# A change to a kernel

A Trainium2 kernel in Tile. Each change is traced through the code before it is run; then its result is given, and at the end why.

## The inputs

From the reference program:

~~~python
kernel_name = 'mk_decoder_postln_d4_seqx_r8_5ed7bc'
~~~

The reference program's inputs, by name, type and shape:

~~~text
x: float32 [16, 256, 128]
ctx_1024: float32 [16, 64, 128]
mask_BxS2_bk0: bool [16, 64]
mask_BxS_bk0: bool [16, 256]
mask_Bx1x1xS2_ff0: float32 [16, 1, 1, 64]
L0_attn_W_f: float32 [128, 128]
L0_attn_b_f: float32 [128]
L0_attn_W_i: float32 [128, 128]
L0_attn_b_i: float32 [128]
L0_attn_W_h: float32 [128, 128]
L0_attn_b_h: float32 [128]
L0_xattn_Wq: float32 [128, 128]
L0_xattn_Wkv: float32 [256, 128]
L0_xattn_Wout: float32 [128, 128]
L0_xattn_bout: float32 [128]
L0_ffn_clip_x: float32 [1]
L0_ffn_clip_down: float32 [1]
L0_ffn_w_gate: float32 [352, 128]
L0_ffn_w_up: float32 [352, 128]
L0_ffn_w_down: float32 [128, 352]
L1_attn_Wq: float32 [128, 128]
L1_attn_bq: float32 [128]
L1_attn_Wk: float32 [128, 128]
L1_attn_bk: float32 [128]
L1_attn_Wv: float32 [128, 128]
L1_attn_bv: float32 [128]
L1_attn_Wo: float32 [128, 128]
L1_attn_bo: float32 [128]
L1_xattn_Wq: float32 [128, 1024]
L1_xattn_Wkv: float32 [128, 2048]
L1_xattn_Wout: float32 [1024, 128]
L1_xattn_bout: float32 [128]
L1_ffn_gate_w: float32 [8, 128]
L1_ffn_ln_w: float32 [128]
L1_ffn_ln_b: float32 [128]
L1_ffn_fc1s: float32 [8, 512, 128]
L1_ffn_b1s: float32 [8, 512]
L1_ffn_fc2s: float32 [8, 128, 512]
L1_ffn_b2s: float32 [8, 128]
L2_attn_in_proj: float32 [128, 64]
L2_attn_out_proj: float32 [64, 128]
L2_attn_frequencies: float32 [64]
L2_attn_decays: float32 [64]
L2_attn_ss_W: float32 [128, 128]
L2_attn_ss_b: float32 [128]
L2_attn_gate_W: float32 [128, 128]
L2_attn_gate_b: float32 [128]
L2_attn_fin_W: float32 [128, 128]
L2_attn_fin_b: float32 [128]
L2_xattn_Wq: float32 [128, 128]
L2_xattn_bq: float32 [128]
L2_xattn_Wk: float32 [128, 128]
L2_xattn_bk: float32 [128]
L2_xattn_Wv: float32 [128, 128]
L2_xattn_bv: float32 [128]
L2_xattn_Wo: float32 [128, 128]
L2_xattn_bo: float32 [128]
L2_ffn_rhs: float32 [128, 128]
L3_attn_Wq: float32 [128, 128]
L3_attn_bq: float32 [128]
L3_attn_Wk: float32 [128, 128]
L3_attn_bk: float32 [128]
L3_attn_Wv: float32 [128, 256]
L3_attn_bv: float32 [256]
L3_attn_Wg: float32 [128, 256]
L3_attn_bg: float32 [256]
L3_attn_Wo: float32 [256, 128]
L3_attn_bo: float32 [128]
L3_xattn_cq_w: float32 [128, 128]
L3_xattn_cq_b: float32 [128]
L3_xattn_ck_w: float32 [128, 128]
L3_xattn_ck_b: float32 [128]
L3_xattn_cv_w: float32 [128, 128]
L3_xattn_cv_b: float32 [128]
L3_xattn_co_w: float32 [128, 128]
L3_xattn_co_b: float32 [128]
L3_xattn_co_g: float32 [128]
L3_xattn_co_be: float32 [128]
L3_xattn_sq_w: float32 [128, 128]
L3_xattn_sq_b: float32 [128]
L3_xattn_sk_w: float32 [128, 128]
L3_xattn_sk_b: float32 [128]
L3_xattn_sv_w: float32 [128, 128]
L3_xattn_sv_b: float32 [128]
L3_xattn_so_w: float32 [128, 128]
L3_xattn_so_b: float32 [128]
L3_xattn_so_g: float32 [128]
L3_xattn_so_be: float32 [128]
L3_xattn_fi_w: float32 [128, 512]
L3_xattn_fi_b: float32 [512]
L3_xattn_fo_w: float32 [512, 128]
L3_xattn_fo_b: float32 [128]
L3_xattn_fo_g: float32 [128]
L3_xattn_fo_be: float32 [128]
L3_ffn_w1_w: float32 [512, 128]
L3_ffn_w1_s: float32 [512]
L3_ffn_w2_w: float32 [512, 128]
L3_ffn_w2_s: float32 [512]
L3_ffn_h1_w: float32 [512, 512]
L3_ffn_h1_s: float32 [512]
L3_ffn_h2_w: float32 [512, 512]
L3_ffn_h2_s: float32 [512]
L3_ffn_w3_w: float32 [128, 512]
L3_ffn_w3_s: float32 [128]
~~~

## The kernel

This version passes the check below. Parts that the changes do not touch are left out, as marked.

~~~python
import math
from contextlib import ExitStack, contextmanager
import numpy as np
import concourse.bass as bass
import concourse.tile as tile
from concourse import bass_isa, mybir
from concourse.masks import make_identity
from concourse._compat import with_exitstack
FP = mybir.dt.float32
BF = mybir.dt.bfloat16
I32 = mybir.dt.int32
U8 = mybir.dt.uint8
# ... lines 13 to 15 left out
B, S, D, SC = 16, 256, 128, 64
NT = B * S
NTI = NT // 128
NG = NT // 512
H = 16
EPS = 1e-5
MAGIC = 12582912.0
def _t(a):
    return np.ascontiguousarray(a.T)
def _rows(a):
    k, n = a.shape
    return np.ascontiguousarray(a.reshape(k // 128, 128, n).transpose(1, 0, 2)).reshape(128, -1)
def _col(v):
    return np.ascontiguousarray(v.reshape(-1, 128).T)
def _swap(a):
    return np.ascontiguousarray(a.reshape(a.shape[0], -1, 2)[:, :, ::-1]).reshape(a.shape)
def _pack(parts):
# ... lines 33 to 36 left out
    return np.ascontiguousarray(np.concatenate([a for _, a in parts], axis=1)), at
def _pack_rows(parts):
# ... lines 39 to 42 left out
    return np.ascontiguousarray(np.concatenate([a.reshape(1, -1) for _, a in parts], axis=1)), at
def _constants():
    p = np.arange(128)
    hm = (p[:, None] // 8 == np.arange(H)[None, :]).astype(np.float32)
    dm = (p[:, None] // 16 == np.arange(8)[None, :]).astype(np.float32)
    hm4 = (p[:, None] // 8 % 4 == np.arange(4)[None, :]).astype(np.float32)
    col = np.arange(32)
    on2 = np.stack([col[None, :] // 8 == 2 * u + p[:, None] // 64 for u in range(2)], 1).astype(np.float32)
    on4 = np.broadcast_to((np.arange(32)[None, :] // 8 == np.arange(4)[:, None]).reshape(1, 128), (128, 128)).astype(np.float32)
    tri = (p[:, None] <= p[None, :]).astype(np.float32)
    ones = np.ones((128, 128), np.float32)
    n = 512
    f = np.arange(256) + 0.5
    t = np.arange(256)
    th = 2.0 * np.pi * np.outer(t, f) / n
    fwd = np.concatenate([np.cos(th), np.sin(th)], axis=1).astype(np.float32)
    inv = (np.concatenate([np.cos(th).T, np.sin(th).T], axis=0) * (2.0 / n)).astype(np.float32)
    kd = D // H
    lin = np.linspace(0.0, 1.0, kd // 2, dtype=np.float32)
    angle = np.repeat((np.float32(1.0) / np.float32(10000.0) ** lin).astype(np.float32), 2)
    idx = np.arange(S, dtype=np.float32)
    arg = (idx[:, None] * angle[None, :]).astype(np.float32).astype(np.float64)
    sin, cos = np.sin(arg), np.cos(arg)
    dec = np.log(1.0 - 2.0 ** (-5.0 - np.arange(H)))
    grow = np.exp(dec[:, None] * np.arange(S)[None, :])
    norm = np.sqrt(np.cumsum(grow, axis=1))
    sgn = np.tile(np.array([-1.0, 1.0]), kd // 2)
    qs, ks = grow / norm, (1.0 / grow) * kd ** -0.5
    tab = []
    for sc in (qs, ks):
        tab.append((sc[:, None, :] * cos.T[None, :, :]).reshape(128, S))
        tab.append((sc[:, None, :] * (sin * sgn).T[None, :, :]).reshape(128, S))
    ret = np.concatenate(tab, axis=1).astype(np.float32)
    seg = np.arange(4)
    dist = np.abs(seg[:, None] - seg[None, :])
    wseg = np.where((dist > 0) & (dist <= 2), 0.25, 0.0)
    q32 = np.arange(32)
    a64, n16 = p // 64, p % 64 // 16
    sd = np.stack([(q32[None, :] < 16) & (q32[None, :] == (8 * u + 4 * a64 + n16)[:, None]) for u in range(2)], 1)
    so = np.stack([(q32[None, :] >= 16) & (q32[None, :] % 4 == (2 * u + a64)[:, None]) for u in range(2)], 1)
    wq = np.where((p % 32 < 16)[:, None], wseg[p % 4][:, np.arange(S) // 64], 1.0)
    rd = np.stack([(p % 32)[:, None] == (8 * u + 4 * a64 + n16)[None, :] for u in range(2)], 1)
# ... lines 85 to 90 stand in the diff
    dft = [("fwd", _rows(fwd)), ("inv", _rows(inv))]
    small = [("hm", hm), ("dm", dm), ("hm4", hm4), ("on4", on4), ("on2", on2.reshape(128, 64)), ("tri", tri), ("ones", ones), ("slot", slot), ("jcol", jcol)]
    x2 = np.arange(256)
    gm = (x2[None, :] == 120 + p[:, None] // 16) / 16.0
# ... lines 95 to 101 stand in the diff
        if cols:
            arrays["w_" + name], at["w_" + name] = _pack(cols)
        if rows:
            arrays["r_" + name], at["r_" + name] = _pack_rows(rows)
    arrays["x"] = np.ascontiguousarray(x["x"]).reshape(NT, D)
    arrays["ctx"] = np.ascontiguousarray(x["ctx_1024"]).reshape(B * SC, D)
    qm = np.ascontiguousarray(x["mask_BxS_bk0"])
    km = np.ascontiguousarray(x["mask_BxS2_bk0"])
# ... lines 110 to 116 stand in the diff
    add("a0", [("f", _t(w["W_f"])), ("i", _t(w["W_i"])), ("h", _t(w["W_h"])),
               ("bf", _col(w["b_f"])), ("bi", _col(w["b_i"])), ("bh", _col(w["b_h"]))])
    w = g("L0_xattn_")
    add("x0", [("q", _t(w["Wq"])), ("k", _t(w["Wkv"][:128])), ("v", _t(w["Wkv"][128:])), ("o", _t(w["Wout"]))],
        [("bo", w["bout"])])
    w = g("L0_ffn_")
    pad = lambda a: np.concatenate([a, np.zeros((32, 128), a.dtype)], axis=0)
    add("f0", [("g", _rows(pad(w["w_gate"]))), ("u", _rows(pad(w["w_up"]))),
               ("d", np.ascontiguousarray(pad(w["w_down"].T).T))],
        [("cx", w["clip_x"]), ("cd", w["clip_down"])])
    w = g("L1_attn_")
    add("a1", [("q", w["Wq"]), ("k", w["Wk"]), ("v", w["Wv"]), ("o", w["Wo"]),
# ... lines 129 to 135 stand in the diff
        [("b2", w["b2s"])])
    fc1 = w["fc1s"].transpose(0, 2, 1)
    fc2 = w["fc2s"].transpose(0, 2, 1).reshape(8, 4, 128, 128).transpose(0, 2, 1, 3).reshape(8, 128, 512)
    arrays["moe"] = np.ascontiguousarray(np.concatenate([fc1, fc2], axis=2))
    w = g("L2_attn_")
    arrays["p64"] = np.ascontiguousarray(np.concatenate(
        [w["in_proj"].T, w["out_proj"], w["frequencies"].reshape(64, 1), w["decays"].reshape(64, 1)], axis=1))
    add("a2", [("s", _t(w["ss_W"])), ("g", _t(w["gate_W"])), ("o", _t(w["fin_W"])),
               ("bs", _col(w["ss_b"])), ("bg", _col(w["gate_b"]))] + dft,
        [("bo", w["fin_b"])])
    w = g("L2_xattn_")
    add("x2", [("q", _t(w["Wq"])), ("k", _t(w["Wk"])), ("v", _t(w["Wv"])), ("o", _t(w["Wo"])),
               ("bq", _col(w["bq"])), ("bk", _col(w["bk"]))], [("bv", w["bv"]), ("bo", w["bo"])])
    add("f2", [("w", np.ascontiguousarray(x["L2_ffn_rhs"]))])
    w = g("L3_attn_")
    sw = lambda v: _swap(v.reshape(1, -1)).reshape(-1)
    add("a3", [("q", w["Wq"]), ("qs", _swap(w["Wq"])), ("k", w["Wk"]), ("ks", _swap(w["Wk"])),
               ("v", w["Wv"]), ("g", w["Wg"]), ("o", _rows(w["Wo"])),
               ("bq", _col(w["bq"])), ("bqs", _col(sw(w["bq"]))), ("bk", _col(w["bk"])), ("bks", _col(sw(w["bk"]))),
               ("bg", _col(w["bg"]))] + ret,
        [("bv", w["bv"]), ("bo", w["bo"])])
    w = g("L3_xattn_")
    mk = np.ascontiguousarray(x["mask_Bx1x1xS2_ff0"]).reshape(B, SC)
    add("x3", [(n, w[n + "_w"]) for n in ("cq", "ck", "cv", "co", "sq", "sk", "sv", "so", "fi")]
        + [("fo", _rows(w["fo_w"]))]
# ... lines 161 to 165 left out
    add("f3", [("w1", _t(w["w1_w"])), ("w2", _t(w["w2_w"])), ("h1", _rows(_t(w["h1_w"]))),
               ("h2", _rows(_t(w["h2_w"]))), ("w3", _rows(_t(w["w3_w"])))]
        + [(n, _col(w[n])) for n in ("w1_s", "w2_s", "h1_s", "h2_s")], [("w3_s", w["w3_s"])])
    return arrays, at
class Net:
    def __init__(self, ctx, tc, ins, at):
        self.tc, self.nc, self.ins, self.at = tc, tc.nc, ins, at
        pool = lambda n, b, **k: ctx.enter_context(tc.tile_pool(name=n, bufs=b, **k))
# ... lines 174 to 180 left out
        self.xT = self.cp.tile([128, NT], FP, name="xT")
# ... lines 182 to 189 left out
    def nm(self, s):
        self.uid += 1
        return f"{s}_{self.uid}"
    @contextmanager
    def layer(self, name):
        pool = self.tc.tile_pool
        with pool(name=name, bufs=1) as self.lp, pool(name=name + "w", bufs=2) as self.wk:
            yield
    @contextmanager
    def banks(self, **tags):
        with ExitStack() as st:
            pool = lambda t, n: st.enter_context(
                self.tc.tile_pool(name=self.nm(t), bufs=n, space=bass.MemoryType.PSUM))
            self.ps = {t: (pool(t, n), k) for t, (n, k) in tags.items()}
            yield
    def common(self):
        return self.banks(ps1=(4, 1), ps2=(2, 2))
    def bank(self, tag, shape=None):
        pool, k = self.ps[tag]
        return pool.tile(list(shape or (128, 512 * k)), FP, tag=tag, name=self.nm(tag))
    def p1(self, shape=(128, 512), dt=FP):
        return self.ps["ps1"][0].tile(list(shape), dt, tag="ps1", name=self.nm("ps1"))
    def p2(self, shape=(128, 1024), dt=FP):
        return self.ps["ps2"][0].tile(list(shape), dt, tag="ps2", name=self.nm("ps2"))
    @contextmanager
    def in_order(self):
        self.last = []
        yield
        self.last = None
    def put(self, ins):
        if self.last is not None:
            for before in self.last:
                self.tc.add_manual_dep(ins.ins, before.ins.name, mybir.DependencyInfo(
                    mybir.DependencyClass.NoSync, mybir.DependencyReason.DATA), reason="in_order")
            self.last = [ins]
    def work(self, tag, shape, dt=FP, bufs=None):
        k = {} if bufs is None else {"bufs": bufs}
        return self.wk.tile(list(shape), dt, tag=tag, name=self.nm(tag), **k)
    def small(self, tag, shape, dt=FP, bufs=None):
        k = {} if bufs is None else {"bufs": bufs}
        return self.sm.tile(list(shape), dt, tag=tag, name=self.nm(tag), **k)
    def weights(self, name):
        nc, out = self.nc, {}
        if "w_" + name in self.ins:
            src = self.ins["w_" + name]
            big = src.shape[1] > 2500
            t = self.wp.tile(list(src.shape), FP, tag="big" if big else "w", bufs=1 if big else 2, name=self.nm("w_" + name))
            nc.sync.dma_start(out=t, in_=src)
            out.update({k: t[:, o:o + m] for k, (o, m) in self.at["w_" + name].items()})
        if "r_" + name in self.ins:
            src = self.ins["r_" + name]
            t = self.wp.tile([128, src.shape[1]], FP, tag="r", name=self.nm("r_" + name))
            nc.sync.dma_start(out=t, in_=src.broadcast_to([128, src.shape[1]]))
            out.update({"r_" + k: t[:, o:o + m] for k, (o, m) in self.at["r_" + name].items()})
        return out
    def mm(self, out, lhsT, rhs, start=True, stop=True):
        self.put(self.nc.tensor.matmul(out=out, lhsT=lhsT, rhs=rhs, start=start, stop=stop))
    def part(self, out, lhsT, rhs, start, stop):
        self.put(self.nc.tensor.matmul(out=out, lhsT=lhsT, rhs=rhs, start=start, stop=stop, skip_group_check=True))
    def tr(self, out, in_, ident=None):
        self.put(self.nc.tensor.transpose(out, in_, self.ident if ident is None else ident))
    def load_x(self):
        nc = self.nc
        src = self.ins["x"].rearrange("(t p) d -> p t d", p=128)
        for g in range(NG):
            nc.sync.dma_start(out=self.xt[:, 4 * g:4 * g + 4, :], in_=src[:, 4 * g:4 * g + 4, :])
            self.transposed(g)
    def transposed(self, g):
        ps = self.bank("m" if "m" in self.ps else "ps1")
        for j in range(4):
            self.tr(ps[:, 128 * j:128 * j + 128], self.xt[:, 4 * g + j, :])
        self.nc.scalar.copy(self.xT[:, 512 * g:512 * g + 512], ps)
    def load_ctx(self):
        nc = self.nc
        self.ctx2 = self.cp.tile([128, B, 2, SC], FP, name="ctx2")
        src = self.ins["ctx"].rearrange("(t p) d -> p t d", p=128)
        raw = self.work("lin", [128, 8, 128], bufs=1)
        nc.scalar.dma_start(out=raw, in_=src)
        for g in range(2):
            ps = self.p1()
            for j in range(4):
                self.tr(ps[:, 128 * j:128 * j + 128], raw[:, 4 * g + j, :])
            v = ps.rearrange("p (b k) -> p b k", k=SC)
            nc.scalar.copy(self.ctx2[:, 8 * g:8 * g + 8, 0, :], v)
            nc.vector.tensor_copy(self.ctx2[:, 8 * g:8 * g + 8, 1, :], v)
# ... lines 275 to 296 left out
    def biased(self, g, row):
        t = self.work("xb", [128, 4, D])
        self.nc.gpsimd.tensor_tensor(t, self.xt[:, 4 * g:4 * g + 4, :],
                                     row.unsqueeze(1).broadcast_to([128, 4, D]), ALU.add)
        return t
    def tail(self, g, y, res=None, transpose=True):
        nc = self.nc
        cur = self.xt[:, 4 * g:4 * g + 4, :]
        r = self.work("r", [128, 4, D], bufs=3)
        nc.vector.tensor_tensor(r, y, cur if res is None else res, ALU.add)
        self.norm(r, cur)
        if transpose:
            self.transposed(g)
# ... lines 310 to 314 left out
        for ps, n in ((pf, "f"), (pi, "i"), (ph, "h")):
# ... lines 316 to 336 left out
def cross_attention(s, wq, wk, wv, wo, bq, bk, bv, finish, mask=None):
    nc = s.nc
    kT = s.lp.tile([128, B * SC], FP, name=s.nm("kT"))
    vxs = [s.lp.tile([128, 4, 4, 96], FP, name=s.nm("vx")) for _ in range(2)]
# ... lines 341 to 344 left out
    q, kb, es, oT, y = {}, {}, {}, {}, {}
    def values(g):
        ps = s.bank("m")
        for j in range(4):
            s.mm(ps[:, 128 * j:128 * j + 128], s.ctx2[:, 4 * g + j, :, :].rearrange("p a k -> p (a k)"), wv)
        v = ps.rearrange("p (b i u a d) -> p (b i) u a d", b=4, i=4, u=2, a=2)
        dst = vxs[g % 2].rearrange("p b i (u x) -> p (b i) u x", u=2)
        for a in range(2):
            r = slice(64 * a, 64 * a + 64)
            da = dst[r, :, :, 8 * a:8 * a + 8]
            if bv is None:
                nc.vector.tensor_copy(da, v[r, :, :, a, :])
            else:
                row = bv[r, :].rearrange("p (i u a d) -> p i u a d", i=4, u=2, a=2)[:, :, :, a, :]
                for j in range(4):
                    nc.vector.tensor_tensor(da[:, 4 * j:4 * j + 4], v[r, 4 * j:4 * j + 4, :, a, :], row, ALU.add)
    def queries(g):
        ps = s.bank("m")
# ... lines 363 to 365 left out
    def keys(b):
        kb[b] = s.work("kb", [128, 4, SC])
        nc.gpsimd.tensor_tensor(kb[b], kT[:, SC * b:SC * b + SC].unsqueeze(1).broadcast_to([128, 4, SC]), hm4, ALU.mult)
    def scores(b):
        qb = q[b // 2][:, 256 * (b % 2):256 * (b % 2) + 256]
        sc = [s.bank("sc", [128, 2, 2, S]) for _ in range(2)]
        for u in range(2):
            for i in range(4):
                r = slice(32 * i, 32 * i + 32)
                s.mm(sc[i // 2][:, i % 2, u, :],
                     kb[b][r, 2 * u:2 * u + 2, :].rearrange("p j k -> p (j k)"), qb[r, :])
        e = es[b] = s.work("e", [128, 4, 2, S])
        for h in range(2):
            eu = e[:, 2 * h:2 * h + 2, :, :]
            if mask is None:
                nc.scalar.activation(eu, sc[h], AF.Exp, scale=8 ** -0.5)
            else:
                mk, nmx = mask
                if h == 0:
                    nc.vector.tensor_scalar(eu, sc[h], 8 ** -0.5, mk[:, b:b + 1], ALU.mult, ALU.add)
                else:
                    nc.scalar.activation(eu, sc[h], AF.Identity, scale=8 ** -0.5, bias=mk[:, b:b + 1])
                nc.scalar.activation(eu, eu, AF.Exp, bias=nmx[:, b:b + 1])
    def sums(b):
        nd = s.bank("nd", [128, 2, S])
        vx = vxs[b // 4 % 2]
        for w in range(2):
            for u in range(2):
                for i in range(4):
                    s.mm(nd[32 * i:32 * i + 32, w, :], on[:, u, :] if w else vx[:, b % 4, i, 32 * u:32 * u + 32],
                         es[b][:, i, u, :], u == 0, u == 1)
        oT[b] = normalized(s, nd)
    with s.banks(sc=(2, 2), nd=(2, 1), y=(1, 1), m=(1, 1)), s.in_order():
# ... lines 399 to 429 left out
def evac_dve(s, out, ps, bias=None):
# ... lines 431 to 434 left out
def evac(s, out, ps, bias=None):
# ... lines 436 to 438 left out
        s.nc.scalar.activation(out, ps, AF.Identity, bias=bias)
def project_heads(s, av, dh, wo, y):
    nc = s.nc
    v = av.rearrange("p t (h d) -> p t h d", h=H)
    rc = s.small("rc", [128, 2, H])
# ... lines 444 to 447 left out
def project(s, o, wo, y):
    pt = s.p1([128, 2, 128])
    for t in range(2):
        s.tr(pt[:, t, :], o[:, t, :])
    oT = s.work("oT", [128, 2, 128])
# ... lines 453 to 478 left out
    sc = s.small(name, [128, 2], bufs=1)
# ... lines 480 to 483 left out
def layer_f0(s, w):
# ... lines 485 to 496 left out
        sc = s.small("ws" + n, [128, 3], bufs=1)
# ... lines 498 to 503 left out
        ps = s.p1([128, 3, 128], BF)
# ... lines 505 to 510 left out
    ps = s.p1([128, 128])
    s.tr(ps, wsc["d"][:, 0:1].broadcast_to([128, 128]))
    nc.scalar.copy(drow, ps)
    part = s.small("part", [128, 24], bufs=1)
# ... lines 515 to 523 left out
    part = s.small("part", [128, 24], bufs=1)
    for g in range(NG):
        cols = slice(512 * g, 512 * g + 512)
        xq = s.work("xq", [128, 512], BF)
# ... lines 528 to 550 left out
def layer_a1(s, w):
    nc = s.nc
    vxs = [s.lp.tile([128, 5, 4, 96], FP, name=f"vxs{i}") for i in range(2)]
    for t in vxs:
        nc.gpsimd.memset(t, 0.0)
    hm4 = s.c["hm4"].unsqueeze(2).broadcast_to([128, 4, 64])
# ... lines 557 to 560 left out
    q, k, kb, eo, ed, oT, num, rw = {}, {}, {}, {}, {}, {}, {}, {}
    def project(d, n, g, wt, bias):
        ps = s.bank("m")
        s.mm(ps, wt, s.xT[:, 512 * g:512 * g + 512])
        d[g] = s.work(n, [128, 512])
        evac(s, d[g], ps, bias)
    def keys(b):
        kb[b] = [s.work(n, [128, m, 4, 64]) for n, m in (("kb4", 4), ("kbd", 1))]
        kk = k[b // 2][:, S * (b % 2):S * (b % 2) + S]
        nc.gpsimd.tensor_tensor(kb[b][0], kk.rearrange("p (g k) -> p g k", g=4).unsqueeze(2).broadcast_to([128, 4, 4, 64]),
                                hm4.unsqueeze(1).broadcast_to([128, 4, 4, 64]), ALU.mult)
        nc.gpsimd.tensor_tensor(kb[b][1][:, 0], kk[:, 0:S:4].unsqueeze(1).broadcast_to([128, 4, 64]), hm4, ALU.mult)
    def values(b):
        xb = s.xT[:, S * b:S * b + S]
        ps = s.bank("m")
        for g in range(5):
            xs = xb[:, 64 * g:64 * g + 64] if g < 4 else xb[:, 0:S:4]
            for a in range(2):
                s.mm(ps[64 * a:64 * a + 64, 64 * g:64 * g + 64], xs, wv[:, :, a, :])
        v = ps[:, 0:320].rearrange("p (g i u d) -> p g i u d", g=5, i=4, u=2)
        dst = vxs[b % 2].rearrange("p g i (u x) -> p g i u x", u=2)
        for a in range(2):
            h = slice(64 * a, 64 * a + 64)
            for u in range(2):
                nc.vector.tensor_tensor(dst[h, :, :, u, 8 * a:8 * a + 8], v[h, :, :, u, :],
                                        bv[h, :, u, a, :].unsqueeze(1).broadcast_to([64, 5, 4, 8]), ALU.add)
    def own_scores(b):
        qb = q[b // 2][:, S * (b % 2):S * (b % 2) + S]
        sc = [s.bank("sc", [128, 2, 4, 2, 64]) for _ in range(2)]
        for g in range(4):
            for u in range(2):
                for i in range(4):
                    r = slice(32 * i, 32 * i + 32)
                    s.mm(sc[i // 2][:, i % 2, g, u, :], kb[b][0][r, g, 2 * u:2 * u + 2, :].rearrange("p j k -> p (j k)"),
                         qb[r, 64 * g:64 * g + 64])
        eo[b] = s.work("eo", [128, 4, 4, 2, 64])
        for h in range(2):
            nc.scalar.activation(eo[b][:, 2 * h:2 * h + 2], sc[h], AF.Exp, scale=8 ** -0.5)
    def far_scores(b):
        qb = q[b // 2][:, S * (b % 2):S * (b % 2) + S]
        sc = [s.bank("sc", [128, 2, 2, S]) for _ in range(2)]
        for u in range(2):
            for i in range(4):
                r = slice(32 * i, 32 * i + 32)
                s.mm(sc[i // 2][:, i % 2, u, :], kb[b][1][r, 0, 2 * u:2 * u + 2, :].rearrange("p j k -> p (j k)"), qb[r, :])
        ed[b] = s.work("e", [128, 4, 2, S])
        for h in range(2):
            nc.scalar.activation(ed[b][:, 2 * h:2 * h + 2], sc[h], AF.Exp, scale=8 ** -0.5)
    def sums(b):
        den = s.bank("den", [128, 2, S])
        for u in range(2):
            for i in range(4):
                s.part(den[32 * i:32 * i + 32, 0, :], sd[:, u, :], ed[b][:, i, u, :], u == 0, False)
        for g in range(4):
            for u in range(2):
                for i in range(4):
                    s.part(den[32 * i:32 * i + 32, 0, 64 * g:64 * g + 64], so[:, u, :], eo[b][:, i, g, u, :],
                           False, u == 1)
        rc = s.work("rcT", [128, S])
        nc.vector.reciprocal(rc, den[:, 0, :])
        nc.vector.tensor_tensor(rc, rc, w["wq"], ALU.mult)
        rw[b] = den, rc
        num[b] = s.bank("num", [128, 2, S])
        for g in range(4):
            for u in range(2):
                for i in range(4):
                    s.mm(num[b][32 * i:32 * i + 32, 0, 64 * g:64 * g + 64], vxs[b % 2][:, g, i, 32 * u:32 * u + 32],
                         eo[b][:, i, g, u, :], u == 0, u == 1)
    def scaled(b):
        den, rc = rw[b]
        sc = [s.bank("sc", [128, 2, 2, S]) for _ in range(2)]
        for u in range(2):
            for i in range(4):
                r = slice(32 * i, 32 * i + 32)
                s.mm(sc[i // 2][:, i % 2, u, :], rd[r, u, :], rc[r, :])
        s.mm(den[:, 1, :], w["ro"], rc)
        for h in range(2):
            e = ed[b][:, 2 * h:2 * h + 2]
            nc.vector.tensor_tensor(e, e, sc[h], ALU.mult)
        ro = s.work("ro", [128, S])
        nc.scalar.copy(ro, den[:, 1, :])
        nc.vector.tensor_tensor(ro, ro, num[b][:, 0, :], ALU.mult)
        rw[b] = ro
    def far_sums(b):
        for u in range(2):
            for i in range(4):
                s.mm(num[b][32 * i:32 * i + 32, 1, :], vxs[b % 2][:, 4, i, 32 * u:32 * u + 32], ed[b][:, i, u, :],
                     u == 0, u == 1)
        oT[b] = s.work("oTn", [128, S], bufs=3)
        nc.vector.tensor_tensor(oT[b], rw[b], num[b][:, 1, :], ALU.add)
    def out(g):
        y = s.bank("m", [128, 4, D])
        for j in range(4):
            s.mm(y[:, j, :], oT[2 * g + j // 2][:, 128 * (j % 2):128 * (j % 2) + 128], w["o"])
        s.tail(g, y, s.biased(g, w["r_bo"]), transpose=False)
    with s.banks(sc=(2, 2), den=(1, 1), num=(2, 1), m=(1, 1)), s.in_order():
        project(q, "qT", 0, w["q"], w["bq"])
        project(k, "kTs", 0, w["k"], w["bk"])
        keys(0)
        keys(1)
        values(0)
        project(q, "qT", 1, w["q"], w["bq"])
        own_scores(0)
        far_scores(0)
        for b in range(B + 4):
            if b + 1 < B:
                own_scores(b + 1)
            if 1 <= b <= B:
                far_sums(b - 1)
            if b < B:
                sums(b)
            if b + 1 < B:
                far_scores(b + 1)
                values(b + 1)
            g = (b + 3) // 2
            if g < NG:
                project(*((k, "kTs", g, w["k"], w["bk"]) if b % 2 == 0 else (q, "qT", g, w["q"], w["bq"])))
            if b < B:
                scaled(b)
            if b % 2 == 1 and 3 <= b and b // 2 - 2 >= 0 and b // 2 - 2 < NG:
                s.transposed(b // 2 - 2)
            if b % 2 == 1 and 3 <= b <= B + 1:
                out(b // 2 - 1)
            if b + 2 < B:
                keys(b + 2)
def layer_x1(s, w):
    nc = s.nc
    qu = s.lp.tile([128, NT], U8, name="qu")
    nc.scalar.dma_start(out=qu, in_=s.ins["qm"].broadcast_to([128, NT]))
    ku = s.lp.tile([128, B * SC], U8, name="ku")
    nc.scalar.dma_start(out=ku, in_=s.ins["km"].broadcast_to([128, B * SC]))
    kt = s.lp.tile([128, B], U8, name="kt")
# ... lines 693 to 775 stand in the diff
    dram = s.dram.tile([NT, D + NE], FP, name="xcat")
    acc = s.dram.tile([NT, D], FP, name="acc")
    nc.sync.dma_start(out=acc.rearrange("(t p) d -> p t d", p=128), in_=s.xt)
    nc.sync.dma_start(out=dram[:, 0:D].rearrange("(t p) d -> p t d", p=128), in_=s.xt)
    ps = s.p1([128, NTI, NE])
    for j in range(NTI):
        s.mm(ps[:, j, :], s.xT[:, 128 * j:128 * j + 128], w["g"])
    mx = s.lp.tile([128, NTI], FP, name="mx")
    nc.vector.tensor_reduce(mx, ps, AX.X, ALU.max)
    sct = s.lp.tile([128, NTI, NE], FP, name="sct")
    nc.vector.tensor_tensor(sct, ps, mx.unsqueeze(2).broadcast_to([128, NTI, NE]), ALU.subtract)
    nc.scalar.activation(sct, sct, AF.Exp)
    nc.vector.tensor_reduce(mx, sct, AX.X, ALU.add)
    nc.vector.reciprocal(mx, mx)
    nc.vector.tensor_tensor(sct, sct, mx.unsqueeze(2).broadcast_to([128, NTI, NE]), ALU.mult)
    nc.sync.dma_start(out=dram[:, D:D + NE].rearrange("(t p) e -> p t e", p=128), in_=sct)
    sc = s.lp.tile([128, NE, NTI], FP, name="sc")
    nc.vector.tensor_copy(sc, sct.rearrange("p t e -> p e t"))
    wide = lambda a: a.unsqueeze(2).broadcast_to([128, NE, NTI])
# ... lines 795 to 820 left out
    ps = s.p1([128, NE, NTI])
# ... lines 822 to 826 left out
    before = s.lp.tile([128, NE, NTI], FP, name="before")
    nc.vector.tensor_tensor_scan(flat(before), flat(keep), flat(tot), 0.0, ALU.mult, ALU.add)
    nc.vector.tensor_tensor(before, before, tot, ALU.subtract)
    ps = s.p1([128, NE, NTI])
# ... lines 831 to 836 left out
    ps = s.p2([NTI, NE, 128])
    for e in range(NE):
        s.mm(ps[:, e, :], sel[:, e, :], s.c["tri"])
    nc.scalar.copy(pl[:, :, 0:128], ps)
    ps = s.p1([NTI, NE])
# ... lines 842 to 844 left out
    nc.vector.tensor_tensor(pl[:, :, 128], upto, pl[:, :, 127], ALU.subtract)
    nc.vector.tensor_scalar(pl[:, :, 129], s.c["jcol"][0:NTI, :].broadcast_to([NTI, NE]), 128.0, None, ALU.mult)
    idx = s.lp.tile([128, NE, 4], I32, name="idx")
    for e in range(NE):
        iota = w["iota"][0:NTI, :]
        lt = s.work("lt", [NTI, K])
        nc.vector.tensor_scalar(lt, iota, upto[:, e:e + 1], None, ALU.is_lt)
        nc.vector.scalar_tensor_tensor(lt, iota, pl[:, e, 128:129], lt, ALU.is_ge, ALU.mult)
        ps = s.p2([128, 2, 512])
# ... lines 854 to 857 left out
        nc.vector.tensor_tensor(rank, s.c["slot"].rearrange("p (a b) -> p a b", a=2), v[:, :, :, 128], ALU.subtract)
        le = s.work("le", [128, 2, 2, 128])
        nc.vector.tensor_tensor(le, v[:, :, :, 0:128], rank.unsqueeze(3).broadcast_to([128, 2, 2, 128]), ALU.is_le)
        nc.vector.tensor_reduce(rank, le, AX.X, ALU.add)
        nc.vector.tensor_tensor(idx[:, e, :].rearrange("p (a b) -> p a b", a=2), rank, v[:, :, :, 129], ALU.add)
    for e in range(NE):
        mw = s.work("mw", [128, 1024], bufs=3)
        nc.scalar.dma_start(out=mw, in_=s.ins["moe"][e])
        xg = s.work("xg", [128, 4, D + NE], bufs=3)
# ... lines 867 to 872 left out
        ps = s.p1()
        for c in range(4):
            s.tr(ps[:, 128 * c:128 * c + 128], n[:, c, :])
        yT = s.work("yT", [128, K])
        nc.scalar.activation(yT, ps, AF.Identity, bias=w["lb"], scale=w["lw"])
# ... lines 878 to 887 left out
        nc.vector.tensor_tensor(oy, y, w["r_b2"][:, D * e:D * e + D].unsqueeze(1).broadcast_to([128, 4, D]), ALU.add)
        nc.vector.tensor_tensor(oy, oy, xg[:, :, D + e:D + e + 1].broadcast_to([128, 4, D]), ALU.mult)
# ... lines 890 to 894 left out
    for g in range(NG):
        y = s.work("yx", [128, 4, D])
        nc.sync.dma_start(out=y, in_=src[:, 4 * g:4 * g + 4, :])
        s.tail(g, y)
def layer_a2(s, w):
# ... lines 900 to 904 left out
    nc.gpsimd.iota(ti, [[1, S]], base=0, channel_multiplier=0)
# ... lines 906 to 908 left out
    nc.vector.tensor_scalar(fr[:, 0:1], p[:, 256:257], float(np.float32(2.0 * np.pi)), None, ALU.mult)
    nc.scalar.activation(fr[:, 1:2], p[:, 257:258], AF.Exp)
# ... lines 911 to 915 left out
    nc.vector.tensor_scalar(turn, turn, MAGIC, None, ALU.subtract)
    c1 = 6.28125
    c2 = math.floor((2.0 * math.pi - c1) * 2.0 ** 17) / 2.0 ** 17
# ... lines 919 to 923 left out
    nc.scalar.activation(t, t, AF.Exp, scale=fr[:, 1:2])
# ... lines 925 to 929 left out
    ps = s.p1([128, 2, D])
    for k in range(2):
        s.mm(ps[:, k, :], t[:, 128 * k:128 * k + 128], pr)
    kt = s.lp.tile([128, 2, D], FP, name="kt")
    nc.scalar.copy(kt, ps)
    ps = s.p1([128, 4, D])
# ... lines 936 to 976 left out
def layer_f2(s, w):
# ... lines 978 to 990 left out
    for g in range(NG):
# ... lines 992 to 1001 left out
        xq = s.work("xq2", [128, 4, D], BF)
        nc.vector.tensor_scalar(xq, t, MAGIC, None, ALU.subtract)
        ps = s.p1([128, 4, 128], BF)
        for j in range(4):
            s.tr(ps[:, j, :], xq[:, j, :], idb)
        qT = s.work("qT2", [128, 4, 128], BF)
# ... lines 1008 to 1015 left out
def layer_a3(s, w):
# ... lines 1017 to 1051 left out
    def mixed(g):
        xg = s.xT[:, 512 * g:512 * g + 512]
        q, k = turned("q", cq, sq, xg), turned("k", ck, sk, xg)
        for b in range(2):
            n = (2 * g + b) % 8
            vz, qb, kk = vzs[b], q[:, b, :], k[:, b, :]
            kb = s.work("kb4", [128, 4, S])
# ... lines 1059 to 1066 left out
            kt = s.work("kt", [128, 128])
# ... lines 1068 to 1101 left out
        ps = s.p1([128, 2, S])
# ... lines 1103 to 1146 left out
def layer_x3(s, w):
    nc = s.nc
    x0 = s.lp.tile([128, NTI, D], FP, name="x0")
# ... lines 1150 to 1154 left out
    def normed(g, y, n, out):
        row = lambda k: w["r_" + n + k].unsqueeze(1).broadcast_to([128, 4, D])
        r = s.work("r", [128, 4, D], bufs=3)
        nc.vector.tensor_tensor(r, y, s.biased(g, w["r_" + n + "_b"]), ALU.add)
# ... lines 1159 to 1169 left out
    with s.common():
        for g in range(NG):
            h = s.work("e", [128, 4, 512])
            for c in range(4):
                ps = s.p1()
                s.mm(ps, w["fi"][:, 128 * c:128 * c + 128], s.xT[:, 512 * g:512 * g + 512])
# ... lines 1176 to 1182 left out
            s.tail(g, out, x0[:, 4 * g:4 * g + 4, :])
def self_attention(s, wq, wk, wv, wo, bq, bk, bv, finish):
    nc = s.nc
    vxs = [s.lp.tile([128, 2, 4, 128], FP, name=s.nm("vs")) for i in range(3)]
    for t in vxs:
        nc.gpsimd.memset(t, 0.0)
    hm4 = s.c["hm4"].unsqueeze(2).broadcast_to([128, 4, S])
    on = s.c["on4"].rearrange("p (j k) -> p j k", j=4)
    row = bv.rearrange("p (i j d) -> p i j d", i=4, j=4)
    q, k, kb, es, oT, y, nd = {}, {}, {}, {}, {}, {}, {}
    def project(d, n, g, wt, bias):
        ps = s.bank("m")
        s.mm(ps, wt, s.xT[:, 512 * g:512 * g + 512])
        d[g] = s.work(n, [128, 512])
        evac_dve(s, d[g], ps, bias)
    def batch(n):
        ps = s.bank("m", [128, 2, 256])
        for t in range(2):
            s.mm(ps[:, t, 0:128], s.xT[:, S * n + 128 * t:S * n + 128 * t + 128], wv)
        pv = ps[:, :, 0:128].rearrange("p t (i j d) -> p t i j d", i=4, j=4)
        for j in range(4):
            nc.vector.tensor_tensor(vxs[n % 3][:, :, :, 40 * j:40 * j + 8], pv[:, :, :, j, :],
                                    row[:, :, j, :].unsqueeze(1).broadcast_to([128, 2, 4, 8]), ALU.add)
        kb[n] = s.work("kb4", [128, 4, S])
        o = S * (n % 2)
        nc.gpsimd.tensor_tensor(kb[n], k[n // 2][:, o:o + S].unsqueeze(1).broadcast_to([128, 4, S]), hm4, ALU.mult)
    def scores(n, j):
        o = S * (n % 2)
        sc = [s.bank("sc", [128, 2, 2, S]) for _ in range(2)]
        for t in range(2):
            for i in range(4):
                r = slice(32 * i, 32 * i + 32)
                s.mm(sc[i // 2][:, i % 2, t, :], kb[n][r, j, 128 * t:128 * t + 128], q[n // 2][r, o:o + S])
        e = es[n, j] = s.work("e", [128, 4, 2, S])
        for h in range(2):
            nc.scalar.activation(e[:, 2 * h:2 * h + 2, :, :], sc[h], AF.Exp, scale=8 ** -0.5)
    def sums(n, j):
        if j == 0:
            nd[n] = s.bank("nd", [128, 2, S])
        for w in range(2):
            for t in range(2):
                for i in range(4):
                    s.part(nd[n][32 * i:32 * i + 32, w, :],
                           on[:, j, :] if w else vxs[n % 3][:, t, i, 32 * j:32 * j + 32],
                           es[n, j][:, i, t, :], j == t == w == 0, j == 3 and t == 1)
        if j == 3:
            oT[n] = normalized(s, nd[n])
    with s.banks(sc=(2, 2), nd=(2, 1), y=(1, 1), m=(1, 1)), s.in_order():
        project(q, "qT", 0, wq, bq)
        project(k, "kTs", 0, wk, bk)
        batch(0)
        scores(0, 0)
        for n in range(B + 4):
            for j in range(4):
                if n < B and (n, j) != (B - 1, 3):
                    scores(n + j // 3, (j + 1) % 4)
                if n < B:
                    sums(n, j)
                g = n // 2 + 1
                if n % 2 == 0 and g < NG and j in (0, 1):
                    project(*((q, "qT", g, wq, bq), (k, "kTs", g, wk, bk))[j])
                if n + 1 < B and j == 2:
                    batch(n + 1)
                if 1 <= n <= B and j == 1:
                    out_product(s, y, oT, n - 1, wo, finish)
                if n % 2 == 1 and n >= 3 and j == 0 and n // 2 - 1 < NG:
                    s.transposed(n // 2 - 1)
def normalized(s, nd):
    rc = s.work("rcT", [128, S], bufs=1)
    s.nc.vector.reciprocal(rc, nd[:, 1, :])
    oT = s.work("oTn", [128, S])
    s.nc.vector.tensor_tensor(oT, nd[:, 0, :], rc, ALU.mult)
    return oT
def layer_f3(s, w):
# ... lines 1257 to 1265 left out
    row = w["r_w3_s"].unsqueeze(1).broadcast_to([128, 4, D])
    for g in range(NG):
        xg = s.xT[:, 512 * g:512 * g + 512].unsqueeze(1)
        h = s.work("h", [128, 4, 512])
        for c, ps, sc in product("w1", xg, 1):
            nc.scalar.activation(h[:, c, :], ps, AF.Silu, scale=sc)
        for c, ps, sc in product("w2", xg, 1):
            nc.vector.scalar_tensor_tensor(h[:, c, :], ps, sc, h[:, c, :], ALU.mult, ALU.mult)
        for n in ("h1", "h2"):
            o = s.work(n, [128, 4, 512])
            for c, ps, sc in product(n, h, 4):
                nc.scalar.activation(o[:, c, :], ps, AF.Gelu, scale=sc)
# ... lines 1278 to 1280 left out
            for c in range(4):
                s.mm(y[:, j, :], h[:, c, 128 * j:128 * j + 128], w3[:, c, :], c == 0, c == 3)
        ys = s.work("ys", [128, 4, D])
        nc.vector.tensor_tensor(ys, y, row, ALU.mult)
        s.tail(g, ys, transpose=False)
LAYERS = (("a0", layer_a0), ("x0", layer_x0), ("f0", layer_f0),
          ("a1", layer_a1), ("x1", layer_x1), ("f1", layer_f1),
          ("a2", layer_a2), ("x2", layer_x2), ("f2", layer_f2),
          ("a3", layer_a3), ("x3", layer_x3), ("f3", layer_f3))
@with_exitstack
def tile_decoder(ctx, tc, ins, at, out):
    s = Net(ctx, tc, ins, at)
    w = s.weights(LAYERS[0][0])
    with s.layer("in"), s.common():
        s.load_x()
        s.load_ctx()
# ... lines 1297 to 1303 stand in the diff
                    run(s, w)
        w = ahead
    s.store_x(out)
def kernel(**inputs):
    import concourse.bacc as bacc
    from concourse.bass_utils import run_bass_kernel_spmd
    arrays, at = _layout({n: np.asarray(a) for n, a in inputs.items()})
    nc = bacc.Bacc("TRN2", target_bir_lowering=False, num_devices=1)
    ins = {n: nc.dram_tensor(f"in_{n}", a.shape, mybir.dt.from_np(a.dtype), kind="ExternalInput").ap()
           for n, a in arrays.items()}
    out = nc.dram_tensor("out_x", (NT, D), FP, kind="ExternalOutput").ap()
    with tile.TileContext(nc) as tc:
        tile_decoder(tc, ins, at, out)
    r = run_bass_kernel_spmd(nc, [{f"in_{n}": a for n, a in arrays.items()}], core_ids=[0])
    return r.results[0]["out_x"].reshape(B, S, D)
~~~

## The check

Each version is built for the chip and then run in the instruction-level simulator with its race detector on. The run must end, and the outputs must be finite and agree with the reference within bounds. A version can fail by a data race, a semaphore race, a deadlock, NaN or inf, wrong values, a read of memory that it has not written, or a refusal by the build. The simulator fills memory that was never written with NaN and refuses most reads of bytes that still belong to an earlier tile. Tile gives a tile its slot at its first write; tiles of one tag take their slots in the order in which the code first writes them, while other ready work may be reordered; a deadlock over slots is found when the kernel is built.

## Change 1, to the kernel above

~~~diff
--- before.py
+++ after.py
@@ -85,6 +85,12 @@
     ro = p[:, None] == (32 * (p // 32) + 16 + p % 32 // 8)[None, :]
     own = [(n, np.ascontiguousarray(a.reshape(128, -1)).astype(np.float32)) for n, a in
            (("sd", sd), ("so", so), ("wq", wq), ("rd", rd), ("ro", ro))]
+    il = np.stack([q32[None, :] % 4 == (2 * u + a64)[:, None] for u in range(2)], 1)
+    h4 = np.arange(256) // 64
+    c1 = (p % 32)[:, None] == h4[None, :]
+    c2 = (p % 32)[:, None] == 16 + h4[None, :]
+    back = [(n, np.ascontiguousarray(a.reshape(128, -1)).astype(np.float32)) for n, a in
+            (("il", il), ("c1", c1), ("c2", c2), ("rm", p % 32 < 16))]
     iot = np.broadcast_to(np.arange(512, dtype=np.float32), (128, 512))
     slot = (np.arange(4)[None, :] * 128 + p[:, None]).astype(np.float32)
     jcol = p[:, None].astype(np.float32)
@@ -95,7 +101,7 @@
     gs = (x2[None, :] == 112 + p[:, None] // 8)
     gb = (p[:, None, None] % 32 == 8 * np.arange(4)[None, :, None] + p[None, None, :] // 16)
     grp = [("gm", gm.astype(np.float32)), ("gs", gs.astype(np.float32)), ("gb", gb.reshape(128, 512).astype(np.float32))]
-    return small, dft, [("ret", ret)] + grp, [("iota", iot)], own
+    return small, dft, [("ret", ret)] + grp, [("iota", iot)], own, back
 def _layout(x):
     arrays, at = {}, {}
     def add(name, cols, rows=()):
@@ -110,7 +116,7 @@
     arrays["qm"] = qm.reshape(1, NT)
     arrays["km"] = km.reshape(1, B * SC)
     arrays["kmt"] = np.ascontiguousarray(np.concatenate([km.T, km.T], axis=0))
-    small, dft, ret, iota, own = _constants()
+    small, dft, ret, iota, own, back = _constants()
     add("const", small)
     g = lambda p: {k[len(p):]: v for k, v in x.items() if k.startswith(p)}
     w = g("L0_attn_")
@@ -129,7 +135,8 @@
                ("bq", _col(w["bq"])), ("bk", _col(w["bk"]))] + own,
         [("bv", w["bv"]), ("bo", w["bo"])])
     w = g("L1_xattn_")
-    add("x1", [("q", w["Wq"]), ("k", w["Wkv"][:, :1024]), ("v", w["Wkv"][:, 1024:]), ("o", _rows(w["Wout"]))],
+    add("x1", [("q", _rows(_t(w["Wq"]))), ("k", _rows(_t(w["Wkv"][:, :1024]))), ("v", _rows(_t(w["Wkv"][:, 1024:]))),
+               ("o", _rows(w["Wout"]))] + back,
         [("bo", w["bout"])])
     w = g("L1_ffn_")
     add("f1", [("g", _t(w["gate_w"])), ("lw", _col(w["ln_w"])), ("lb", _col(w["ln_b"])), ("b1", _col(w["b1s"]))] + iota,
@@ -693,83 +700,117 @@
     nc.scalar.dma_start(out=kt, in_=s.ins["kmt"])
     some = s.lp.tile([128, B], FP, name="some")
     nc.vector.tensor_reduce(some, ku.rearrange("p (b k) -> p b k", k=SC), AX.X, ALU.max)
-    nkm = s.lp.tile([128, B], FP, name="nkm")
-    nc.vector.tensor_scalar(nkm, kt, 1.0, None, ALU.subtract)
-    kbs = [s.lp.tile([128, 2, 8, 128], FP, name=f"kb{i}") for i in range(2)]
-    vxs = [s.lp.tile([128, 8, 130], FP, name=f"vx{i}") for i in range(2)]
-    for t in kbs:
-        nc.gpsimd.memset(t, 0.0)
-    for t in vxs:
-        nc.gpsimd.memset(t, 0.0)
-        nc.gpsimd.memset(t[0:64, :, 64:65], 1.0)
-        nc.gpsimd.memset(t[64:128, :, 129:130], 1.0)
-    y = None
-    for b in range(B):
+    ktf = s.lp.tile([128, B], FP, name="ktf")
+    nc.vector.tensor_scalar(ktf, kt, 1.0, None, ALU.mult)
+    nku = s.lp.tile([128, B, SC], FP, name="nku")
+    nc.vector.tensor_scalar(nku.rearrange("p b k -> p (b k)"), ku, 1.0, None, ALU.subtract)
+    il, c1, c2 = w["il"], w["c1"].rearrange("p (h k) -> p h k", h=4), w["c2"].rearrange("p (h k) -> p h k", h=4)
+    wqk = s.lp.tile([128, 8, 2, 128], FP, name="wqk")
+    wvo = s.lp.tile([128, 2, 8, 128], FP, name="wvo")
+    kk, vo, xq, es, y, rws, rps, ts = {}, {}, {}, {}, {}, {}, {}, {}
+    def mask(b):
         cols = slice(S * b, S * b + S)
         qe = s.work("qe", [128, S])
         nc.vector.tensor_scalar(qe, qu[:, cols], some[:, b:b + 1], None, ALU.mult)
-        qT = s.work("qT1", [128, 8, S])
+        xq[b] = s.work("xq1", [128, S])
+        nc.gpsimd.tensor_tensor(xq[b], s.xT[:, cols], qe, ALU.mult)
+        t = s.work("t64", [128, S])
+        nc.gpsimd.tensor_scalar(t, qe, -64.0, 64.0, ALU.mult, ALU.add)
+        q2 = s.work("qe2", [128, S])
+        nc.gpsimd.tensor_scalar(q2, qe, w["rm"], None, ALU.max)
+        rp = rps[b] = s.work("rp", [128, 4, SC])
+        nc.gpsimd.tensor_tensor(rp, c2, nku[:, b, :].unsqueeze(1).broadcast_to([128, 4, SC]), ALU.mult)
+        nc.gpsimd.tensor_tensor(rp, rp, c1, ALU.add)
+        d = s.work("ild", [128, 64])
+        nc.gpsimd.tensor_scalar(d, il, ktf[:, b:b + 1], None, ALU.mult)
+        ts[b] = t, q2, d
+    def keys(g, u):
+        if u == 0:
+            kk[g] = s.work("kk", [128, 2, 16, SC])
+        ps = s.bank("m", [128, 4, 128])
+        for h in range(4):
+            s.mm(ps[:, h, :], wqk[:, 2 * u + h // 2, h % 2, :], s.ctx2[:, 2 * g:2 * g + 2, 0, :])
+        nc.scalar.copy(kk[g][:, :, 4 * u:4 * u + 4, :].rearrange("p b h k -> p h b k"),
+                       ps.rearrange("p h (b k) -> p h b k", b=2))
+    def values(b):
+        vo[b] = s.work("vo", [128, 8, 128], bufs=3)
+        for u in range(2):
+            ps = s.bank("m")
+            for a in range(2):
+                s.mm(ps[64 * a:64 * a + 64, :], s.ctx2[:, b, 0, :],
+                     wvo[:, a, 4 * u:4 * u + 4, :].rearrange("p c d -> p (c d)"))
+            nc.scalar.copy(vo[b][:, 4 * u:4 * u + 4, :].rearrange("p c d -> p (c d)"), ps)
+    def scores(b):
+        es[b] = s.work("e", [128, 8, S], bufs=3)
+        for u in range(2):
+            sc = s.bank("sc", [128, 4, S])
+            for c in range(4):
+                s.mm(sc[:, c, :], kk[b // 2][:, b % 2, 2 * (4 * u + c):2 * (4 * u + c) + 2, :].rearrange("p a k -> p (a k)"),
+                     xq[b])
+            nc.scalar.activation(es[b][:, 4 * u:4 * u + 4, :], sc, AF.Exp, scale=0.125)
+    def sums(b):
+        t, q2, d = ts[b]
+        den = s.bank("den", [128, S])
+        for u in range(2):
+            for i in range(4):
+                s.part(den[32 * i:32 * i + 32, :], d[:, 32 * u:32 * u + 32], es[b][:, 2 * i + u, :], u == 0, u == 1)
+        rw = rws[b] = s.work("rw", [128, S])
+        nc.vector.tensor_tensor(rw, den, t, ALU.max)
+        nc.vector.reciprocal(rw, rw)
+        nc.vector.tensor_tensor(rw, rw, q2, ALU.mult)
+    def scaled(b):
+        sc = [s.bank("sc", [128, 4, S]) for _ in range(2)]
+        for u in range(2):
+            for i in range(4):
+                r = slice(32 * i, 32 * i + 32)
+                s.mm(sc[i // 2][:, 2 * (i % 2) + u, :], rps[b][r, 2 * u:2 * u + 2, :].rearrange("p a k -> p (a k)"),
+                     rws[b][r, :])
+        for h in range(2):
+            e = es[b][:, 4 * h:4 * h + 4, :]
+            nc.vector.tensor_tensor(e, e, sc[h], ALU.mult)
+    def outputs(b):
+        g = b // 2
+        if b % 2 == 0:
+            y[g] = s.bank("y", [128, 4, D])
+        for t in range(2):
+            for c in range(8):
+                s.mm(y[g][:, 2 * (b % 2) + t, :], es[b][:, c, 128 * t:128 * t + 128], vo[b][:, c, :], c == 0, c == 7)
+        if b % 2 == 1:
+            s.tail(g, y[g], s.biased(g, w["r_bo"]), transpose=False)
+    with s.banks(sc=(2, 2), den=(1, 1), y=(1, 1), m=(2, 1)), s.in_order():
+        for c0 in range(0, 8, 4):
+            for out, n0, n1 in ((wqk, "k", "q"), (wvo, "v", "o")):
+                ps = [s.bank("m") for _ in range(2)]
+                for c in range(4):
+                    for a in range(2):
+                        r, o = slice(64 * a, 64 * a + 64), 128 * (c0 + c)
+                        s.mm(ps[a][:, 128 * c:128 * c + 128], w[n0][r, o:o + 128], w[n1][r, o:o + 128])
+                for a in range(2):
+                    to = wqk[:, c0:c0 + 4, a, :] if out is wqk else wvo[:, a, c0:c0 + 4, :]
+                    (nc.scalar.copy if a else nc.vector.tensor_copy)(to, ps[a].rearrange("p (c d) -> p c d", c=4))
+        mask(0)
         for u in range(4):
-            ps = s.p1([128, 2, S])
-            for c in range(2):
-                s.mm(ps[:, c, :], w["q"][:, 128 * (2 * u + c):128 * (2 * u + c) + 128], s.xT[:, cols])
-            nc.vector.tensor_tensor(qT[:, 2 * u:2 * u + 2, :], ps,
-                                    qe.unsqueeze(1).broadcast_to([128, 2, S]), ALU.mult)
-        if b % 2 == 0:
-            kb = kbs[b // 2 % 2]
-            for u in range(2):
-                ps = s.p1([128, 4, 2, SC])
-                for c in range(4):
-                    s.mm(ps[:, c, :, :], w["k"][:, 128 * (4 * u + c):128 * (4 * u + c) + 128],
-                         s.ctx2[:, b:b + 2, 0, :])
-                for a in range(2):
-                    r = slice(64 * a, 64 * a + 64)
-                    nc.scalar.copy(kb[r, :, 4 * u:4 * u + 4, 64 * a:64 * a + 64],
-                                   ps[r, :, :, :].rearrange("p c b k -> p b c k"))
-        vx = vxs[b % 2]
-        pv = s.p2()
-        for u in range(2):
-            s.mm(pv[:, 512 * u:512 * u + 512], s.ctx2[:, b, :, :].rearrange("p a k -> p (a k)"),
-                 w["v"][:, 512 * u:512 * u + 512])
-        pv = pv.rearrange("p (c a d) -> p c a d", c=8, a=2)
-        for a in range(2):
-            r = slice(64 * a, 64 * a + 64)
-            nc.scalar.copy(vx[r, :, 65 * a:65 * a + 64], pv[r, :, a, :])
-        am = s.work("am", [128, S])
-        nc.gpsimd.tensor_scalar(am, qe, nkm[:, b:b + 1], 1.0, ALU.mult, ALU.add)
-        e = s.work("e", [128, 8, S])
-        for u in range(2):
-            sc = s.p2([128, 4, S])
-            for c in range(4):
-                s.mm(sc[:, c, :], kb[:, b % 2, 4 * u + c, :],
-                     qT[:, 4 * u + c, :])
-            eu = e[:, 4 * u:4 * u + 4, :]
-            nc.scalar.activation(eu, sc, AF.Exp, scale=0.125)
-            eng = nc.vector if u == 0 else nc.gpsimd
-            eng.tensor_tensor(eu, eu, am.unsqueeze(1).broadcast_to([128, 4, S]), ALU.mult)
-        if b % 2 == 0:
-            y = s.p1([128, 4, D])
-        for t in range(2):
-            o = s.work("o1", [128, H, 64])
-            for c0, n in ((0, 3), (3, 3), (6, 2)):
-                av = s.p1([128, n * 130])
-                for c in range(n):
-                    s.mm(av[:, 130 * c:130 * c + 130], e[:, c0 + c, 128 * t:128 * t + 128], vx[:, c0 + c, :])
-                v = av.rearrange("p (h d) -> p h d", d=65)
-                rc = s.small("rc1", [128, 6])[:, 0:2 * n]
-                nc.vector.reciprocal(rc, v[:, :, 64])
-                nc.vector.tensor_tensor(o[:, 2 * c0:2 * c0 + 2 * n, :], v[:, :, 0:64],
-                                        rc.unsqueeze(2).broadcast_to([128, 2 * n, 64]), ALU.mult)
-            of = o.rearrange("p h d -> p (h d)")
-            pt = s.p2([128, 8, 128])
-            for c in range(8):
-                s.tr(pt[:, c, :], of[:, 128 * c:128 * c + 128])
-            oT = s.work("oT1", [128, 8, 128])
-            nc.scalar.copy(oT, pt)
-            for c in range(8):
-                s.mm(y[:, 2 * (b % 2) + t, :], oT[:, c, :], w["o"][:, 128 * c:128 * c + 128], c == 0, c == 7)
-        if b % 2 == 1:
-            s.tail(b // 2, y, s.biased(b // 2, w["r_bo"]))
+            keys(0, u)
+        values(0)
+        mask(1)
+        scores(0)
+        for b in range(B + 4):
+            if b < B:
+                sums(b)
+            if b + 1 < B:
+                scores(b + 1)
+                values(b + 1)
+            if b // 2 + 1 < NG and b < B:
+                for u in range(2):
+                    keys(b // 2 + 1, 2 * (b % 2) + u)
+            if b < B:
+                scaled(b)
+            if b % 2 == 0 and b >= 4 and b // 2 - 2 < NG:
+                s.transposed(b // 2 - 2)
+            if 1 <= b <= B:
+                outputs(b - 1)
+            if b + 2 < B:
+                mask(b + 2)
 def layer_f1(s, w):
     nc = s.nc
     NE, K = 8, 512
@@ -1297,7 +1338,7 @@
     for n, (name, run) in enumerate(LAYERS):
         ahead = s.weights(LAYERS[n + 1][0]) if n + 1 < len(LAYERS) else None
         with s.layer(name):
-            if name in ("x0", "a1", "x2", "x3"):
+            if name in ("x0", "a1", "x1", "x2", "x3"):
                 run(s, w)
             else:
                 with s.common():
~~~

### Trace

1. The diff, hunk by hunk.
   - `_constants`: adds `il` [128,2,32], `c1` and `c2` [128,256] and `rm` [128], returned as `back`.
   - Its return line and the unpacking in `_layout` both go from five values to six.
   - `add("x1", ...)`: `q`, `k` and `v` become `_rows(_t(...))`, and `back` is appended.
   - `layer_x1`: new `lp` tiles `ktf`, `nku`, `wqk`, `wvo`. New work tags are `xq1`, `t64`, `qe2`, `rp`, `ild`, `kk`, `vo` (3), `e` (3) and `rw`. The body becomes helpers `mask`, `keys`, `values`, `scores`, `sums`, `scaled` and `outputs`, run in a skewed loop. PSUM tags are sc, den, y and m.
   - `tile_decoder`: "x1" joins the layers that open their own banks.

2. Constants and packing. `q32` and `a64` are defined earlier in the same function. `reshape(128, -1)` gives widths 64, 256, 256 and 1. The x1 array is 4096 + 577 = 4673 columns, which still exceeds 2500, so it keeps tag "big" with one buffer. All four names are read from `w`, loaded by the DMA in `weights`. This closes.

3. Folded weights. `_rows(_t(Wk))` puts Wk[n, 128c+p] at [p, 128c+n]. With `r` = 64a..64a+63 and `o` = 128(c0+c), the matmul gives sum over j of Wk[p,j]·Wq[m,j] for head 2(c0+c)+a, stored in `wqk[:, c0:c0+4, a, :]`. The v/o pair gives Wv_h·Wo_h in `wvo[:, a, ...]`. Row tiles a = 0 and a = 1 write separate "m" tiles, so the row-tile PSUM rule in the Trainium skill's "PSUM — Partial Sum Buffer" is met. Each is 4×128 fp32, one bank. This closes.

4. PSUM total. `sc=(2, 2), den=(1, 1), y=(1, 1), m=(2, 1)` is 4+1+1+2 = 8 banks. `transposed` takes "m" when that tag exists. Old `common()` pools are not open, because "x1" is in the tuple. This fits.

5. SBUF growth. The old printed x1 tiles hold about 30.0 KB in `lp` and 53.2 KB in `wk`; the new ones hold about 25.8 KB and 66.0 KB. Growth is near 9 KB. The pool lines and `norm` are left out, so no full total can be formed. The printed f3 weights already hold over 5600 columns in "big", so that slot does not grow. No refusal follows from printed lines.

6. Mask arithmetic. Does the factored mask equal the old `am` and row sum? `d` = il·kt, so den row 32i+q holds the sum of kt·e for head 4i + q%4. For qe = 1, t = 0 and rw = 1/den. For qe = 0, scores are zero and e = 1, so max(den, 64) = 64. Rows below 16 of each quadrant keep 1/den, and rows from 16 up are multiplied by qe. `rp` = c1 + c2·(ku−1), so the scaled product is (1/den)(1 − qe(1−ku)). That is the old weight, with the division folded in. This closes as equal.

7. PSUM in `scaled` and `sums`. In `scaled`, row tile i writes index 2(i%2)+u of `sc[i // 2]`. Each index is 1 KiB, so tile i owns bank i%2 of that tile for both u, and no two row tiles share a bank. In `sums`, i selects the output quadrant; u = 0 starts it and u = 1 adds to it. Zero regions are per bank × quadrant, so no start clears another group's bits. This closes.

8. Operands. GpSimd instructions in `mask` use only SBUF. `keys` gives a [128,128] output and a [128,2,64] moving operand, both 128 elements per partition. The removed code used a 3-D output for the same source. No printed line shows whether the builder compares ranks, so this stays a small uncertainty.

9. `kk`: who writes each head before `scores` reads it? The writer is
   `nc.scalar.copy(kk[g][:, :, 4 * u:4 * u + 4, :]...`, so call u writes heads 4u..4u+3 for both batches of group g. All four calls are needed. The prologue has `for u in range(4): keys(0, u)`, so kk[0] is complete before `scores(0)`.

10. Trip b = 0. `sums(0)`, then `scores(1)`, which reads kk[0], complete. `values(1)` follows. Then `keys(b // 2 + 1, 2 * (b % 2) + u)` gives keys(1,0) and keys(1,1), which allocate kk[1] and write heads 0..7. `scaled(0)` and `mask(2)` follow. kk[1] still lacks heads 8..15.

11. Trip b = 1. `sums(1)`, then `scores(b + 1)` = scores(2). It reads `kk[b // 2]` = kk[1] at batch index 0, heads 2(4u+c) and 2(4u+c)+1. For u = 0 these are heads 0..7, written. For u = 1 they are heads 8..15. Their writers, keys(1,2) and keys(1,3), come later in the same trip, after `values(2)`. Could Tile move the writers ahead? The read comes first in the code, so Tile records the later write as write-after-read and orders it behind. `in_order()` also chains the TensorE matmuls of scores(2) ahead of those of keys(1,2). The read therefore precedes the write on every schedule.

12. What do those bytes hold? kk[0] occupies one of the two slots and is last read in trip 0 by scores(1); kk[1] likely takes the second slot. No kk tile wrote there before. The bytes were either never written or belong to an earlier layer's tile. Both cases are an invalid read.

13. Middle trip b = 7. scores(8) reads kk[4], whose keys(4,2) and keys(4,3) come later in that trip; heads 8..15 would be kk[2]'s. The last such trip is b = 13: scores(14) reads kk[7] before keys(7,2). Every even batch from 2 up has the fault. Odd batches read after completion.

14. Remaining slots. `e` with 3 buffers: scores(b+1) needs the slot of es[b−2], released by outputs(b−2) in trip b−1. `vo` is the same. `kk[g]` needs kk[g−2], last read by scores(2g−3) in trip 2g−4, before trip 2g−2. `y` with one bank: tail(g) is in trip 2g+2 and the next y is in trip 2g+3. No matmul waits on a later one, so no slot cycle appears.

15. Late xT writes. transposed(g) runs in trip 2g+4, after tail(g) in trip 2g+2 and after mask(2g+1), which last reads that xT group. The last is trip 18 with g = 7, inside `range(B + 4)` = 20. This closes.

16. Weighing. The fault in steps 10 to 12 is certain and first met in scores(2). NaN or wrong values would only be its consequences if the read were allowed. A builder objection to operand rank is merely possible, and no race or deadlock was found. The forecast is a refused read of unwritten or stale bytes in heads 8..15 of kk[1].

Verdict before the run: it reads memory that it has not written, or goes out of bounds (chance of passing: 3 in 100).

### Result

The version read memory that it had not written, or went out of bounds.

~~~text
RuntimeError: Attempt to read data for sbuf tensor kk_980_5669 (id: 596) accessed memory that's potentially conflicting with
  - eo_898_5152 (line 234, id: 547)
~~~

## Trying a fix

Steps 10 to 12 found it: `kk_980_5669` (id 596) is the read tile, consistent with kk[1] in `scores(2)`; `eo_898_5152` (line 234, id 547) names the earlier tile whose stale bytes remain. All four `keys` calls must precede each even batch's `scores`.

~~~diff
--- before.py
+++ after.py
@@ -798,10 +798,10 @@
             if b < B:
                 sums(b)
+            if b // 2 + 1 < NG and b < B:
+                for u in range(2):
+                    keys(b // 2 + 1, 2 * (b % 2) + u)
             if b + 1 < B:
                 scores(b + 1)
                 values(b + 1)
-            if b // 2 + 1 < NG and b < B:
-                for u in range(2):
-                    keys(b // 2 + 1, 2 * (b % 2) + u)
             if b < B:
                 scaled(b)
~~~

Trip 2g-1 now runs keys(g,2) and keys(g,3) before scores(2g), so all sixteen heads are written. kk[g] still takes its slot in trip 2g-2, after scores(2g-3) last read kk[g-2] in trip 2g-4. No tile or bank is added, and the `e`, `vo` and `m` counts still suffice. A numerical fault hidden behind the refused read is the remaining risk, but the mask and head indices recount correctly, so passing is likely. Chance of passing: 90 in 100.

The patched version passed the check.

The run confirms that no refused read remains and that outputs agree within bounds; the patched version was not run on a chip. The patch cures the fault. `in_order()` now puts two `keys` calls ahead of `scores(b + 1)` in trips 0 to 13, while only the odd trips need that order.

## Why change 1 failed

The check's stated rule decides the case: most reads of bytes that still belong to an earlier tile are refused, as this one was. Before the change, one trip filled all eight head pairs of `kb` for batches b and b + 1 above the matmuls into `sc`, so no reader ran ahead of its writers.

A chip would be harmed too, as the code order shows: it would score heads 8 to 15 of every even batch from 2 up with leftover bytes (not run).

The trace in hindsight. Steps 9 to 12 decided it. The message settles step 12's open choice, "never written or belong to an earlier layer's tile", for the reported read: the bytes belonged to an earlier layer's tile, that of `layer_a1`.

Step 1 is false in listing "`e` (3)" among "New work tags": the removed code already had `e = s.work("e", [128, 8, S])`; only its buffer count changes.

Step 8 is false in "No printed line shows whether the builder compares ranks": `values` in `layer_a1`, in the version that passes, has a 2-D slice of `ps` as its output and `wv[:, :, a, :]`, which keeps three dimensions, as its moving operand. The patched version, which keeps the operands of `keys`, settles the doubt for the build as well.

To carry over. When a software-pipelined loop fills one tile through several partial calls spread over trips, list for the first trips which slices are written before each reader runs, especially a reader that looks one trip ahead.
